# Key masking for the row maxima of later score pairs moved from the PE accumulation into the vector engine's max reduction

A Trainium2 kernel in raw Bass, reviewed for correctness before it was run.

## The reference

~~~python
import numpy as np
import jax
import jax.numpy as jnp
def _softmax(x, axis=-1):
    return jax.nn.softmax(x, axis=axis)
def _gelu(x):
    return jax.nn.gelu(x, approximate=True)
def _silu(x):
    return jax.nn.silu(x)
def _sigmoid(x):
    return jax.nn.sigmoid(x)
def _layernorm(x, axis=-1, eps=1e-05):
    m = jnp.mean(x, axis=axis, keepdims=True)
    v = jnp.var(x, axis=axis, keepdims=True)
    return (x - m) / jnp.sqrt(v + eps)
def _scatter_add(tgt, idx, src, axis=0):
    return tgt.at[idx].add(src)
def _segment_sum(src, seg, n):
    return jax.ops.segment_sum(src, seg, n)
kernel_name = 'mk_xattn_ffn_d1_seqx_r8_f5868a'
def setup_inputs(seed: int=0):
    np.random.seed(seed)
    _w = jnp.asarray
    def _rec_inputs():
        import jax
        import jax.numpy as jnp
        _rk = jax.random.key(seed)
        x = -0.0002928 + 1 * jax.random.normal(jax.random.fold_in(_rk, 1), (4, 256, 128), jnp.float32)
        _lenS = 256 - jax.random.randint(jax.random.fold_in(_rk, 7), (4,), 0, max(1, 256 // 4) + 1, jnp.int32)
        _lenS2 = 256 - jax.random.randint(jax.random.fold_in(_rk, 8), (4,), 0, max(1, 256 // 4) + 1, jnp.int32)
        _ctx_1024P = jax.random.normal(jax.random.fold_in(_rk, 11), (4, 16, 128), jnp.float32)
        _ctx_1024c = jax.random.dirichlet(jax.random.fold_in(_rk, 511), 0.3 * jnp.ones((16,), jnp.float32), (4, 256))
        _ctx_1024t = jnp.einsum('bsk,bkd->bsd', _ctx_1024c, _ctx_1024P)
        _ctx_1024t = _ctx_1024t * jax.lax.rsqrt(jnp.mean(jnp.square(_ctx_1024t)) + 1e-12) * 0.953939
        ctx_1024 = -1.39393e-06 + 0.999914 * (_ctx_1024t + 0.3 * jax.random.normal(jax.random.fold_in(_rk, 611), (4, 256, 128), jnp.float32))
        _validS = jnp.arange(256)[None, :] < _lenS[:, None]
        _validS2 = jnp.arange(256)[None, :] < _lenS2[:, None]
        _causal = jnp.tril(jnp.ones((256, 256), dtype=bool))
        mask_BxSxS2_ik0 = jnp.where(jnp.broadcast_to(_validS2[:, None, :], (4, 256, 256)), 0, 1).astype(jnp.int32)
        return (x, ctx_1024, mask_BxSxS2_ik0)
    x, ctx_1024, mask_BxSxS2_ik0 = _rec_inputs()
    def _L0_xattn_setup():
        import jax, jax.numpy as jnp
        import numpy as np
        D_MODEL = 128
        NUM_HEADS = 16
        D_K = D_MODEL // NUM_HEADS
        BATCH = 2
        SEQ = 256
        key = jax.random.key(seed)
        k = jax.random.split(key, 8)
        query = jax.random.normal(k[0], (BATCH, SEQ, D_MODEL), dtype=jnp.float32)
        key_t = jax.random.normal(k[1], (BATCH, SEQ, D_MODEL), dtype=jnp.float32)
        value = jax.random.normal(k[2], (BATCH, SEQ, D_MODEL), dtype=jnp.float32)
        mask = jnp.broadcast_to(jnp.tril(jnp.ones((SEQ, SEQ), dtype=jnp.int32)), (BATCH, SEQ, SEQ))
        scale = 1.0 / np.sqrt(D_MODEL)
        w_q = jax.random.normal(k[3], (D_MODEL, D_MODEL), dtype=jnp.float32) * scale
        w_k = jax.random.normal(k[4], (D_MODEL, D_MODEL), dtype=jnp.float32) * scale
        w_v = jax.random.normal(k[5], (D_MODEL, D_MODEL), dtype=jnp.float32) * scale
        w_o = jax.random.normal(k[6], (D_MODEL, D_MODEL), dtype=jnp.float32) * scale
        b_o = jnp.zeros((D_MODEL,), dtype=jnp.float32)
        return {'query': query, 'key': key_t, 'value': value, 'mask': mask, 'w_q': w_q, 'w_k': w_k, 'w_v': w_v, 'w_o': w_o, 'b_o': b_o}
    _L0_xattn_all = _L0_xattn_setup()
    _L0_xattn_in = {k: v for k, v in _L0_xattn_all.items() if k in ('w_q', 'w_k', 'w_v', 'w_o', 'b_o')}
    del _L0_xattn_all
    def _L0_ffn_setup():
        import jax, jax.numpy as jnp
        import numpy as np
        N_EXPERTS = 32
        TOP_K = 8
        N_GROUP = 4
        TOPK_GROUP = 2
        ROUTED_SCALING = 2.5
        def _gate(x, gate_w, gate_bias):
            T, E = (x.shape[0], gate_w.shape[0])
            logits = jnp.einsum('th,eh->te', x, gate_w)
            scores = jax.nn.sigmoid(logits)
            scores_choice = scores + gate_bias[None, :]
            grp = scores_choice.reshape(T, N_GROUP, E // N_GROUP)
            top2, _ = jax.lax.top_k(grp, 2)
            group_scores = top2.sum(-1)
            _, grp_idx = jax.lax.top_k(group_scores, TOPK_GROUP)
            group_mask = jax.nn.one_hot(grp_idx, N_GROUP, dtype=scores.dtype).sum(1)
            expert_mask = jnp.repeat(group_mask, E // N_GROUP, axis=1)
            masked = jnp.where(expert_mask > 0, scores_choice, 0.0)
            _, topk_idx = jax.lax.top_k(masked, TOP_K)
            topk_w = jnp.take_along_axis(scores, topk_idx, axis=1)
            topk_w = topk_w / (topk_w.sum(-1, keepdims=True) + 1e-20)
            topk_w = topk_w * ROUTED_SCALING
            return (topk_idx, topk_w)
        def _mlp(x, wg, wu, wd):
            return jnp.einsum('...i,hi->...h', jax.nn.silu(jnp.einsum('...h,ih->...i', x, wg)) * jnp.einsum('...h,ih->...i', x, wu), wd)
        key = jax.random.key(seed)
        ks = jax.random.split(key, 9)
        B, S, H, I = (2, 64, 128, 64)
        w = 0.02
        return {'hidden_states': jax.random.normal(ks[0], (B, S, H), jnp.float32), 'gate_w': jax.random.normal(ks[1], (N_EXPERTS, H), jnp.float32) * w, 'gate_bias': jax.random.normal(ks[2], (N_EXPERTS,), jnp.float32) * w, 'expert_gate': jax.random.normal(ks[3], (N_EXPERTS, I, H), jnp.float32) * w, 'expert_up': jax.random.normal(ks[4], (N_EXPERTS, I, H), jnp.float32) * w, 'expert_down': jax.random.normal(ks[5], (N_EXPERTS, H, I), jnp.float32) * w, 'shared_gate': jax.random.normal(ks[6], (2 * I, H), jnp.float32) * w, 'shared_up': jax.random.normal(ks[7], (2 * I, H), jnp.float32) * w, 'shared_down': jax.random.normal(ks[8], (H, 2 * I), jnp.float32) * w}
    _L0_ffn_all = _L0_ffn_setup()
    _L0_ffn_in = {k: v for k, v in _L0_ffn_all.items() if k in ('gate_w', 'gate_bias', 'expert_gate', 'expert_up', 'expert_down', 'shared_gate', 'shared_up', 'shared_down')}
    del _L0_ffn_all
    return {'x': x, 'ctx_1024': ctx_1024, 'mask_BxSxS2_ik0': mask_BxSxS2_ik0, 'L0_xattn_w_q': _L0_xattn_in['w_q'], 'L0_xattn_w_k': _L0_xattn_in['w_k'], 'L0_xattn_w_v': _L0_xattn_in['w_v'], 'L0_xattn_w_o': _L0_xattn_in['w_o'], 'L0_xattn_b_o': _L0_xattn_in['b_o'], 'L0_ffn_gate_w': _L0_ffn_in['gate_w'], 'L0_ffn_gate_bias': _L0_ffn_in['gate_bias'], 'L0_ffn_expert_gate': _L0_ffn_in['expert_gate'], 'L0_ffn_expert_up': _L0_ffn_in['expert_up'], 'L0_ffn_expert_down': _L0_ffn_in['expert_down'], 'L0_ffn_shared_gate': _L0_ffn_in['shared_gate'], 'L0_ffn_shared_up': _L0_ffn_in['shared_up'], 'L0_ffn_shared_down': _L0_ffn_in['shared_down']}
def reference(x, ctx_1024, mask_BxSxS2_ik0, L0_xattn_w_q, L0_xattn_w_k, L0_xattn_w_v, L0_xattn_w_o, L0_xattn_b_o, L0_ffn_gate_w, L0_ffn_gate_bias, L0_ffn_expert_gate, L0_ffn_expert_up, L0_ffn_expert_down, L0_ffn_shared_gate, L0_ffn_shared_up, L0_ffn_shared_down):
    import jax
    import jax.numpy as jnp
    def _L0_xattn_ref(query, key, value, mask, w_q, w_k, w_v, w_o, b_o):
        import jax, jax.numpy as jnp
        import numpy as np
        D_MODEL = 128
        NUM_HEADS = 16
        D_K = D_MODEL // NUM_HEADS
        BATCH = 2
        SEQ = 256
        b, s, _ = query.shape
        def split_heads(x):
            return x.reshape(b, s, NUM_HEADS, D_K).transpose(0, 2, 1, 3)
        Q = split_heads(query @ w_q.T)
        K = split_heads(key @ w_k.T)
        V = split_heads(value @ w_v.T)
        scores = jnp.einsum('bhqd,bhkd->bhqk', Q, K) / jnp.sqrt(jnp.asarray(D_K, dtype=Q.dtype))
        scores = jnp.where(mask[:, None, :, :] == 0, -1000000000.0, scores)
        attn = jax.nn.softmax(scores, axis=-1)
        out = jnp.einsum('bhqk,bhkd->bhqd', attn, V)
        out = out.transpose(0, 2, 1, 3).reshape(b, s, D_MODEL)
        return out @ w_o.T + b_o
    def _L0_ffn_ref(hidden_states, gate_w, gate_bias, expert_gate, expert_up, expert_down, shared_gate, shared_up, shared_down):
        import jax, jax.numpy as jnp
        import numpy as np
        N_EXPERTS = 32
        TOP_K = 8
        N_GROUP = 4
        TOPK_GROUP = 2
        ROUTED_SCALING = 2.5
        def _gate(x, gate_w, gate_bias):
            T, E = (x.shape[0], gate_w.shape[0])
            logits = jnp.einsum('th,eh->te', x, gate_w)
            scores = jax.nn.sigmoid(logits)
            scores_choice = scores + gate_bias[None, :]
            grp = scores_choice.reshape(T, N_GROUP, E // N_GROUP)
            top2, _ = jax.lax.top_k(grp, 2)
            group_scores = top2.sum(-1)
            _, grp_idx = jax.lax.top_k(group_scores, TOPK_GROUP)
            group_mask = jax.nn.one_hot(grp_idx, N_GROUP, dtype=scores.dtype).sum(1)
            expert_mask = jnp.repeat(group_mask, E // N_GROUP, axis=1)
            masked = jnp.where(expert_mask > 0, scores_choice, 0.0)
            _, topk_idx = jax.lax.top_k(masked, TOP_K)
            topk_w = jnp.take_along_axis(scores, topk_idx, axis=1)
            topk_w = topk_w / (topk_w.sum(-1, keepdims=True) + 1e-20)
            topk_w = topk_w * ROUTED_SCALING
            return (topk_idx, topk_w)
        def _mlp(x, wg, wu, wd):
            return jnp.einsum('...i,hi->...h', jax.nn.silu(jnp.einsum('...h,ih->...i', x, wg)) * jnp.einsum('...h,ih->...i', x, wu), wd)
        orig_shape = hidden_states.shape
        H = orig_shape[-1]
        residuals = hidden_states
        x = hidden_states.reshape(-1, H)
        topk_idx, topk_w = _gate(x, gate_w, gate_bias)
        g = jnp.einsum('th,eih->eti', x, expert_gate)
        u = jnp.einsum('th,eih->eti', x, expert_up)
        outs = jnp.einsum('eti,ehi->eth', jax.nn.silu(g) * u, expert_down)
        outs_t = jnp.transpose(outs, (1, 0, 2))
        gathered = jnp.take_along_axis(outs_t, topk_idx[:, :, None], axis=1)
        final = (gathered * topk_w[:, :, None]).sum(1)
        shared = _mlp(residuals, shared_gate, shared_up, shared_down)
        return final.reshape(orig_shape) + shared
    x = x + _L0_xattn_ref(_layernorm(x, axis=-1), ctx_1024, ctx_1024, mask_BxSxS2_ik0, L0_xattn_w_q, L0_xattn_w_k, L0_xattn_w_v, L0_xattn_w_o, L0_xattn_b_o)
    x = x + _L0_ffn_ref(_layernorm(x, axis=-1), L0_ffn_gate_w, L0_ffn_gate_bias, L0_ffn_expert_gate, L0_ffn_expert_up, L0_ffn_expert_down, L0_ffn_shared_gate, L0_ffn_shared_up, L0_ffn_shared_down)
    return x
_drawn_inputs = setup_inputs
def setup_inputs(seed=0):
    import zlib
    import numpy as np
    out = dict(_drawn_inputs(seed))
    spreads = {'L0_xattn_b_o': (0.0, 0.1)}
    factors = {'L0_ffn_gate_w': 8.0,
     'L0_ffn_gate_bias': 8.0,
     'L0_ffn_expert_gate': 8.0,
     'L0_ffn_expert_up': 8.0,
     'L0_ffn_expert_down': 8.0,
     'L0_ffn_shared_gate': 8.0,
     'L0_ffn_shared_up': 8.0,
     'L0_ffn_shared_down': 8.0}
    for name, (base, spread) in spreads.items():
        noise = np.random.default_rng([zlib.crc32(name.encode()), seed]).standard_normal(out[name].shape)
        drawn = base * np.exp(spread * noise) if base else spread * noise
        out[name] = jnp.asarray(drawn.astype(out[name].dtype))
    for name, factor in factors.items():
        out[name] = (out[name] * factor).astype(out[name].dtype)
    return out
~~~

## The kernel before

This version passed the check below.

Parts that the change does not touch are left out, as marked.

~~~python
from contextlib import ExitStack
import numpy as np
import concourse.bass as bass
from concourse import mybir
F32 = mybir.dt.float32
F32R = mybir.dt.float32r
BF16 = mybir.dt.bfloat16
I32 = mybir.dt.int32
ALU = mybir.AluOpType
ACT = mybir.ActivationFunctionType
AX = mybir.AxisListType
P = 128
B, S, D = 4, 256, 128
H, DK = 16, 8
T = B * S
NC = T // P
QC = S // P
PAIRS = H // 2
PARTS = 3
BLOCKS = 6
STACK = BLOCKS * DK
STACKM = STACK + PARTS
HALFP = P // 2
VW = 32
E, I = 32, 64
NG, GE = 4, 8
TOPK = 8
FF = E * I + 2 * I
NI = FF // P
HALF = T // 2
HC = HALF // P
MASKED = -float(2**30)
QSCALE = float(1.0 / np.sqrt(np.float32(DK)))
EPS = 1e-5
ROUTED_SCALING = 2.5
FILL = -3.0e38
TAKEN = 3.0e38
AHEAD = 12
SPANS = [(0, S), (S, S), (2 * S, 2 * S)]
def build(nc, x, ctxT, wqT, wkT, wvT, woT, bo, maskq, maskT, gwT, gbias, wgT, wuT, wdT,
          ident, identb, sel, ones, qk_dram, m_dram, outT):
    with ExitStack() as ctx:
        def sb(name, shape, dt):
            return ctx.enter_context(nc.sbuf_tensor(name, shape, dt))
        def psum(name, shape, dt=F32):
            return ctx.enter_context(nc.psum_tensor(name, shape, dt))
        def sem(name):
            return ctx.enter_context(nc.semaphore(name))
        x_sb = sb("x_sb", [P, NC, D], F32)
        xb_sb = x_sb
        bo_sb = sb("bo_sb", [P, D], F32)
        ctxT_sb = sb("ctxT_sb", [P, T], F32)
        wq_sb = sb("wq_sb", [P, P], F32)
        wk_sb = sb("wk_sb", [P, P], F32)
        wv_sb = sb("wv_sb", [P, P], F32)
        wo_sb = sb("wo_sb", [P, P], F32)
        id_sb = sb("id_sb", [P, P], F32)
        idb_sb = sb("idb_sb", [P, P], BF16)
        m_sb = sb("m_sb", [P, 2, B, QC, S], I32)
        mq_sb, mt_sb = m_sb[:, 0], m_sb[:, 1]
        biasq = sb("biasq", [P, B, QC, S], BF16)
        biast = sb("biast", [P, B, QC, S], BF16)
        top_bias = sb("top_bias", [P, NC], F32)
        any_key = sb("any_key", [P, NC], F32)
        stats = sb("stats", [P, NC, 6], F32)
        mean_var = sb("mean_var", [P, NC, 2], F32)
        vareps = sb("vareps", [P, NC], F32)
        rstd = sb("rstd", [P, NC], F32)
        rs = sb("rs", [P, NC], F32)
        minus_half = sb("minus_half", [P, NC], F32)
        xn = sb("xn", [P, NC, D], F32)
        xnT = sb("xnT", [P, T], F32)
        qp = sb("qp", [P, PARTS, T], BF16)
        kp = sb("kp", [P, PARTS, T], BF16)
        rest_q = sb("rest_q", [P, HALF], F32)
        rest_k = sb("rest_k", [P, HALF], F32)
        stack = sb("stack", [P, PAIRS, 2, T], BF16)
        vs = sb("vs", [P, NC, H, VW], F32)
        top = sb("top", [P, B, QC, H], F32)
        top_rest = sb("top_rest", [P, QC, H], F32)
        ntop = sb("ntop", [P, QC, PARTS, H], BF16)
        ntopT = sb("ntopT", [PARTS * H, 2, S], BF16)
        prob = sb("prob", [P, 4, 2, QC, S], F32)
        oT = sb("oT", [P, 2, S], F32)
        zinv = sb("zinv", [P, QC, H // 2], F32)
        o_sb = sb("o_sb", [P, NC, D], F32)
        onT = sb("onT", [P, S], F32)
        x1 = sb("x1", [P, NC, D], F32)
        stats2 = sb("stats2", [P, NC, 6], F32)
        mean_var2 = sb("mean_var2", [P, NC, 2], F32)
        vareps2 = sb("vareps2", [P, NC], F32)
        rstd2 = sb("rstd2", [P, NC], F32)
        xn2 = xn
        xh = sb("xh", [P, T], F32R)
        xl = sb("xl", [P, T], F32R)
        gw_sb = sb("gw_sb", [P, E], F32)
        gwh = sb("gwh", [P, E], F32R)
        gwl = sb("gwl", [P, E], F32R)
        gb_sb = sb("gb_sb", [P, E], F32)
        w_sb = sb("w_sb", [P, FF], F32)
        wgh = sb("wgh", [P, FF], F32R)
        wgl = sb("wgl", [P, FF], F32R)
        wuh = sb("wuh", [P, FF], F32R)
        wul = sb("wul", [P, FF], F32R)
        m_flat = m_sb[:, :, :, :, :].rearrange("p a b c k -> p (a b c k)")
        wd_sb = m_flat[:, 0:FF].bitcast(F32).rearrange("p (c d) -> p c d", d=D)
        sel_sb = m_flat[0:PARTS * E, FF:FF + (NI - 1) * P // 2].bitcast(BF16)
        eneg = sb("eneg", [E, T], F32)
        score = sb("score", [P, NC, E], F32)
        choice = sb("choice", [P, NC, E], F32)
        gtop = sb("gtop", [P, NC, NG, 8], F32)
        gscore = sb("gscore", [P, NC, 10], F32)
        gbest = sb("gbest", [P, NC, 8], F32)
        gtake = sb("gtake", [P, NC, 8], F32)
        gleft = sb("gleft", [P, NC, 10], F32)
        gmask = sb("gmask", [P, NC, NG], F32)
        cmask = sb("cmask", [P, NC, E], F32)
        ebest = sb("ebest", [P, NC, 8], F32)
        eleft = sb("eleft", [P, NC, E], F32)
        wsel = sb("wsel", [P, NC, E], F32)
        wsum = sb("wsum", [P, NC], F32)
        winv = sb("winv", [P, NC], F32)
        wfin = sb("wfin", [P, NC, E], F32)
        wrest = sb("wrest", [P, NC, E], F32)
        wparts = sb("wparts", [P, NC, PARTS, E], BF16)
        wT = sb("wT", [PARTS * E, T], BF16)
        prob_flat = prob[:, :, :, :, :].rearrange("p n j c q -> p (n j c q)")
        gate = prob_flat[:, 0:3 * HALF].rearrange("p (n t) -> p n t", n=3)
        gu = prob_flat[:, 3 * HALF:5 * HALF].rearrange("p (n t) -> p n t", n=2)
        hid = prob_flat[:, 5 * HALF:8 * HALF].rearrange("p (n t) -> p n t", n=3)
        yT = xnT
        s_ps = psum("s_ps", [P, 4, 512])
        t_ps = psum("t_ps", [P, 2, 512])
        o_ps = psum("o_ps", [P, 512])
        m_ps = psum("m_ps", [P, 512])
        m_psb = m_ps[:, :].bitcast(BF16)
        d_xrest, d_ctxrest = sem("loaded_x_rest"), sem("loaded_ctx_rest")
        d_x, d_wq, d_wk, d_wv, d_wo = (sem(f"loaded_{n}") for n in ("x", "wq", "wk", "wv", "wo"))
        d_ctx, d_id, d_idb, d_bo = (sem(f"loaded_{n}") for n in ("ctx", "ident", "identb", "bo"))
        d_mq = [sem(f"loaded_maskq{b}") for b in range(B)]
        d_mt = [sem(f"loaded_maskT{b}") for b in range(B)]
        d_gw, d_gb, d_wg, d_wu, d_wd, d_sel, d_ones = (sem(f"loaded_{n}") for n in ("gw", "gb", "wg", "wu", "wd", "sel", "ones"))
        q_out = [sem(f"q_parts_in_dram{i}") for i in range(len(SPANS))]
        k_out = [sem(f"k_parts_in_dram{i}") for i in range(len(SPANS))]
# ... lines 145 to 163 left out
        s_ready = sem("s_ready")
        top_ready = sem("top_ready")
        ntop_ready = sem("ntop_ready")
        ntopT_ready = sem("ntopT_ready")
# ... lines 168 to 206 left out
        def use(*key):
            return uses.index(tuple(key))
        pair_col = [(b, p) for b in range(B) for p in range(PAIRS)]
        NP = len(pair_col)
        def span_of(b):
            return min(b, 2)
        block = ctx.enter_context(nc.Block())
        @block.sync
# ... lines 215 to 276 left out
        def _(pool):
# ... lines 278 to 287 left out
            for b in range(2, B):
                pool.wait_ge(d_mq[b], 16)
                nc.gpsimd.tensor_scalar(biasq[:, b, :, :], mq_sb[:, b, :, :], 0.0, MASKED,
                                        ALU.is_equal, ALU.mult).then_inc(biasq_ready, 1)
            for b in range(B):
# ... lines 293 to 301 left out
            for c in range(NC):
                last = nc.gpsimd.tensor_tensor(xb_sb[:, c, :], x_sb[:, c, :], bo_sb[:, :], ALU.add)
            last.then_inc(bo_added, 1)
            pool.wait_ge(stack_in[len(SPANS) - 1], 32)
            pool.dma_start(w_sb[:, :], wgT).then_inc(d_wg, 16)
            pool.wait_ge(biasq_ready, B)
            pool.wait_ge(biast_ready, B)
            pool.dma_start(wd_sb[:, :, :], wdT.rearrange("(c p) d -> p c d", p=P)).then_inc(d_wd, 16)
            pool.dma_start(sel_sb, sel).then_inc(d_sel, 16)
            pool.wait_ge(d_gw, 16)
            nc.gpsimd.tensor_copy(gwh[:, :], gw_sb[:, :]).then_inc(gw_split, 1)
            pool.wait_ge(gw_split, 1)
            nc.gpsimd.tensor_tensor(gwl[:, :], gw_sb[:, :], gwh[:, :].bitcast(F32), ALU.subtract).then_inc(gw_split, 1)
            def rstd2_step(b):
                pool.wait_ge(var2_ready, b + 1)
                cs = slice(QC * b, QC * b + QC)
                nc.gpsimd.tensor_tensor(rstd2[:, cs], vareps2[:, cs], minus_half[:, cs], ALU.pow).then_inc(rstd2_ready, 1)
            for r, (hi, lo) in enumerate(((wgh, wgl), (wuh, wul))):
                pool.wait_ge(w_rounded, r + 1)
                nc.gpsimd.tensor_tensor(lo[:, :], w_sb[:, :], hi[:, :].bitcast(F32), ALU.subtract).then_inc(w_split, 1)
                if r == 0:
                    pool.wait_ge(w_split, 1)
                    pool.dma_start(w_sb[:, :], wuT).then_inc(d_wu, 16)
                    rstd2_step(0)
            for b in range(1, B):
                rstd2_step(b)
        @block.tensor
        def _(pe):
            def m_use(*key):
                n = use(*key)
                if n:
                    pe.wait_ge(m_read, n)
            def k_proj(i):
                t0, n = SPANS[i]
                if i:
                    pe.wait_ge(d_ctxrest, 16)
                    pe.wait_ge(k_rest, i)
                nc.tensor.matmul(t_ps[:, 0, 0:n], wk_sb[:, :], ctxT_sb[:, t0:t0 + n],
                                 start=True, stop=True).then_inc(k_ps, 1)
            def x_transposes(i):
                t0, n = SPANS[i]
                m_use("xnT", i)
                pe.wait_ge(xn_ready, (t0 + n) // P)
                for c in range(n // P):
                    last = nc.tensor.transpose(m_ps[:, c * P:(c + 1) * P], xn[:, t0 // P + c, :], id_sb[:, :])
                last.then_inc(m_written, 1)
            def q_proj(i):
                t0, n = SPANS[i]
                pe.wait_ge(xnT_ready, i + 1)
                if i:
                    pe.wait_ge(q_rest, i)
                nc.tensor.matmul(t_ps[:, 1, 0:n], wq_sb[:, :], xnT[:, t0:t0 + n],
                                 start=True, stop=True).then_inc(q_ps, 1)
            def v_proj(i):
                pe.wait_ge(v_ready if i else d_wv, i if i else 16)
                for c in range(4):
                    last = nc.tensor.matmul(o_ps[:, c * P:(c + 1) * P],
                                            ctxT_sb[:, (4 * i + c) * P:(4 * i + c + 1) * P], wv_sb[:, :],
                                            start=True, stop=True)
                last.then_inc(v_ps, 1)
            def scores(n):
                b, p = pair_col[n]
                t0 = b * S
                r = 2 * (n % 2)
                if n >= 2:
                    pe.wait_ge(top_ready, n - 1)
                if p == 0:
                    pe.wait_ge(biasq_ready, b + 1)
                    pe.wait_ge(stack_in[span_of(b)], 32)
                for j in range(2):
                    nc.tensor.matmul(s_ps[:, r + j, :], idb_sb[:, :], biasq[:, b, :, :],
                                     start=True, stop=False, skip_group_check=True)
                for c in range(QC):
                    for j in range(2):
                        rows = slice(HALFP * j, HALFP * j + STACK)
                        last = nc.tensor.matmul(s_ps[:, r + j, c * S:(c + 1) * S],
                                                stack[rows, p, 0, t0 + c * P:t0 + (c + 1) * P],
                                                stack[rows, p, 1, t0:t0 + S],
                                                start=False, stop=True, skip_group_check=True)
                last.then_inc(s_ready, 1)
            def scores_t(n):
                b, p = pair_col[n]
                t0 = b * S
                if n == 0:
                    pe.wait_ge(k_rest, len(SPANS))
                    pe.wait_ge(q_rest, len(SPANS))
                    pe.wait_ge(d_ones, 32)
                if p == 0:
                    pe.wait_ge(biast_ready, b + 1)
                    pe.wait_ge(m_in[b], 32)
                for j in range(2):
                    if n >= 1:
                        pe.wait_ge(p_ready, 2 * n - 1 + j)
                    nc.tensor.matmul(t_ps[:, j, :], idb_sb[:, :], biast[:, b, :, :],
                                     start=True, stop=False, skip_group_check=True)
                    rows = slice(HALFP * j, HALFP * j + STACKM)
                    for c in range(QC):
                        last = nc.tensor.matmul(t_ps[:, j, c * S:(c + 1) * S],
                                                stack[rows, p, 1, t0 + c * P:t0 + (c + 1) * P],
                                                stack[rows, p, 0, t0:t0 + S],
                                                start=False, stop=True, skip_group_check=True)
                    last.then_inc(t_ready, 1)
            def pv(q):
                b, g = divmod(q, 4)
                pe.wait_ge(p_ready, 4 * q + 4)
                if q == 0:
                    pe.wait_ge(v_ready, 2)
                    pe.wait_ge(pool_set, 2)
                if q >= 2 and q % 2 == 0:
                    pe.wait_ge(oT_ready, q // 2)
                for c in range(QC):
                    for j in range(4):
                        n = 2 * q + j // 2
                        last = nc.tensor.matmul(o_ps[32 * j:32 * j + VW, (g % 2) * S:(g % 2 + 1) * S],
                                                vs[:, QC * b + c, 4 * g + j, :],
                                                prob[:, n % 4, j % 2, c, :],
                                                start=(c == 0), stop=(c == QC - 1))
                last.then_inc(pv_done, 1)
            def ntop_transpose(b):
                m_use("ntop", b)
                pe.wait_ge(ntop_ready, b + 1)
                for c in range(QC):
                    last = nc.tensor.transpose(m_psb[0:PARTS * H, c * P:(c + 1) * P], ntop[:, c, :, :], idb_sb[:, :])
                last.then_inc(m_written, 1)
            def o_transpose(b, half):
                m_use("o", b, half)
                pe.wait_ge(oT_ready, 2 * b + half + 1)
                for c in range(QC):
                    for g in range(2):
                        last = nc.tensor.transpose(m_ps[:, (2 * c + g) * P:(2 * c + g + 1) * P],
                                                   oT[:, g, c * P:(c + 1) * P], id_sb[:, :])
                last.then_inc(m_written, 1)
            def on_transpose(b):
                m_use("on", b)
                pe.wait_ge(o_ready, 2 * b + 2)
                for c in range(QC):
                    last = nc.tensor.transpose(m_ps[:, c * P:(c + 1) * P], o_sb[:, QC * b + c, :], id_sb[:, :])
                last.then_inc(m_written, 1)
            def out_proj(b):
                m_use("proj", b)
                pe.wait_ge(onT_ready, b + 1)
                if b == 0:
                    pe.wait_ge(d_wo, 16)
                for c in range(QC):
                    last = nc.tensor.matmul(m_ps[:, c * P:(c + 1) * P], onT[:, c * P:(c + 1) * P], wo_sb[:, :],
                                            start=True, stop=True)
                last.then_inc(m_written, 1)
            def xn2_transpose(b):
# ... lines 450 to 454 left out
            def logits(b):
# ... lines 456 to 460 left out
                out = m_ps[0:E, 0:S]
                nc.tensor.matmul(out, gwh[:, :], xh[:, t], start=True, stop=False)
                nc.tensor.matmul(out, gwh[:, :], xl[:, t], start=False, stop=False)
                nc.tensor.matmul(out, gwl[:, :], xh[:, t], start=False, stop=True).then_inc(m_written, 1)
            def eneg_transpose(f):
                m_use("eneg", f)
# ... lines 467 to 478 left out
            def y_bank(f):
                return o_ps if f == 0 else m_ps
            def residual(f):
                if f == 0:
                    pe.wait_ge(oT_ready, 2 * B)
                else:
                    m_use("wT", 1)
                    pe.wait_ge(m_read, use("wT", 1) + 1)
                pe.wait_ge(x1_ready, 2 * f + 2)
                for c in range(HC):
                    nc.tensor.matmul(y_bank(f)[:, c * P:(c + 1) * P], x1[:, HC * f + c, :], id_sb[:, :],
                                     start=(c == 0), stop=False, skip_group_check=True)
            def gate_up(f, i):
                k = f * NI + i
# ... lines 493 to 496 left out
                if k == 0:
                    pe.wait_ge(top_ready, NP)
                    pe.wait_ge(p_ready, 2 * NP)
                    pe.wait_ge(w_split, 2)
                    pe.wait_ge(d_sel, 16)
                for r, (hi, lo, ready, free) in enumerate(((wgh, wgl, g_ready, gate_ready),
                                                           (wuh, wul, u_ready, gu_ready))):
                    if k >= 2:
                        pe.wait_ge(free, k - 1)
                    out = s_ps[:, 2 * r + k % 2, :]
                    nc.tensor.matmul(out, hi[:, w], xh[:, t], start=True, stop=False)
                    nc.tensor.matmul(out, hi[:, w], xl[:, t], start=False, stop=False)
                    nc.tensor.matmul(out, lo[:, w], xh[:, t], start=False, stop=True).then_inc(ready, 1)
                if i < NI - 1:
                    if i == 0:
# ... lines 512 to 514 left out
                    nc.tensor.matmul(t_ps[:, k % 2, :], sel_sb[:, w], wT[:, t],
                                     start=True, stop=True).then_inc(wb_ready, 1)
            def down(f, i):
                k = f * NI + i
# ... lines 519 to 521 left out
                nc.tensor.matmul(y_bank(f)[:, :], wd_sb[:, i, :], hid[:, k % 3, :],
                                 start=False, stop=(i == NI - 1), skip_group_check=True).then_inc(down_done, 1)
            pe.wait_ge(d_wk, 16)
            pe.wait_ge(d_ctx, 16)
# ... lines 526 to 535 left out
            pe.wait_ge(d_idb, 16)
            for n in range(AHEAD):
                scores(n)
                if n == PAIRS + 1:
# ... lines 540 to 543 left out
            for n in range(NP):
                b, p = pair_col[n]
                if n + AHEAD < NP:
                    scores(n + AHEAD)
                scores_t(n)
                if n >= 2 and n % 2 == 0:
                    pv(n // 2 - 1)
                if (b, p) == (B - 1, 0):
                    eneg_transpose(0)
                if b >= 1 and p == 1:
                    o_transpose(b - 1, 1)
                if b >= 1 and p == 2:
                    on_transpose(b - 1)
                if b >= 1 and p == 3:
                    out_proj(b - 1)
                if p == 4 and b + 1 < B:
                    ntop_transpose(b + 1)
                if p == 5:
                    o_transpose(b, 0)
                if b >= 1 and p == 6:
                    xn2_transpose(b - 1)
                if b >= 1 and p == 7:
                    logits(b - 1)
            w_transpose(0)
# ... lines 568 to 572 left out
            for f in range(2):
                if f == 1:
                    residual(1)
                for i in range(NI + 1):
                    if i < NI:
                        gate_up(f, i)
                    if i >= 1:
                        down(f, i - 1)
                    if f == 0 and i in steps:
                        steps[i]()
        @block.scalar
        def _(act):
# ... lines 585 to 643 left out
            def silu(f, i):
                k = f * NI + i
                act.wait_ge(g_ready, k + 1)
                if k >= 3:
                    act.wait_ge(gu_ready, k - 2)
                nc.scalar.activation(gate[:, k % 3, :], s_ps[:, k % 2, :], ACT.Silu).then_inc(gate_ready, 1)
            def y_copy(f):
                act.wait_ge(down_done, (f + 1) * NI)
                bank = o_ps if f == 0 else m_ps
                nc.scalar.activation(yT[:, f * HALF:(f + 1) * HALF], bank[:, :], ACT.Copy).then_inc(yT_ready, 1)
            def k_high_part(i):
# ... lines 655 to 683 left out
            for n in range(NP):
                b, p = pair_col[n]
                exp(n)
                if n >= 4 and n % 4 == 0:
                    oT_copy(n // 4 - 1)
                if n == 6:
                    w_high(0)
                if n == 12:
                    w_high(1)
                if b >= 1 and p == 2:
                    onT_copy(b - 1)
                if p == 4 and b + 1 < B:
                    ntopT_copy(b + 1)
                if b >= 1 and p == 6:
                    xh_copy(b - 1)
                if b >= 1 and p == 7:
                    eneg_step(b - 1)
            wT_copy(0)
            oT_copy(NP // 4 - 1)
            steps = {2: lambda: onT_copy(B - 1), 6: lambda: xh_copy(B - 1), 7: lambda: eneg_step(B - 1),
                     NI - 1: lambda: wT_copy(1)}
            for f in range(2):
                for i in range(NI):
                    silu(f, i)
                    if f == 0 and i in steps:
                        steps[i]()
                y_copy(f)
        @block.vector
        def _(dve):
            chain = [0]
            def link(ins):
                chain[0] += 1
                ins.then_inc(dve_step, 1)
                dve.wait_ge(dve_step, chain[0])
            def bias_q(b):
                dve.wait_ge(d_mq[b], 16)
                link(nc.vector.tensor_scalar(biasq[:, b, :, :], mq_sb[:, b, :, :], 0.0, MASKED,
                                             ALU.is_equal, ALU.mult))
                dve.sem_inc(biasq_ready, 1)
            def keys_left(b):
                if b >= 2:
                    dve.wait_ge(biasq_ready, b + 1)
                cs = slice(QC * b, QC * b + QC)
                link(nc.vector.tensor_reduce(top_bias[:, cs], biasq[:, b, :, :], AX.X, ALU.max))
                link(nc.vector.tensor_scalar(any_key[:, cs], top_bias[:, cs], MASKED, None, ALU.is_gt))
            def moments(a, e, src, st, mv, ve, ready):
                for c in range(a, e):
                    last = nc.vector.bn_stats(st[:, c, :], src[:, c, :])
                link(last)
                for c in range(a, e):
                    last = nc.vector.bn_aggr(mv[:, c, :], st[:, c, :])
                link(last)
                nc.vector.tensor_scalar(ve[:, a:e], mv[:, a:e, 1], EPS, None, ALU.add).then_inc(ready, 1)
            def normalise(i):
                a, e = SPANS[i][0] // P, sum(SPANS[i]) // P
                dve.wait_ge(rstd_ready, min(i, 1) + 1)
                link(nc.vector.tensor_tensor(rs[:, a:e], rstd[:, a:e], any_key[:, a:e], ALU.mult))
                for c in range(a, e):
                    nc.vector.tensor_scalar(xn[:, c, :], x_sb[:, c, :], mean_var[:, c, 0:1], rs[:, c:c + 1],
                                            ALU.subtract, ALU.mult).then_inc(xn_ready, 1)
            def rest_step(i, bank, parts, high, rest_ready, rest, scale):
                t0, n = SPANS[i]
                dve.wait_ge(high, 2 * i + 1)
                nc.vector.scalar_tensor_tensor(out=rest[:, 0:n], in0=t_ps[:, bank, 0:n], scalar=scale,
                                               in1=parts[:, 0, t0:t0 + n], op0=ALU.mult,
                                               op1=ALU.subtract).then_inc(rest_ready, 1)
            def low_step(i, parts, high, rest_ready, rest, low):
                t0, n = SPANS[i]
                dve.wait_ge(high, 2 * i + 2)
                dve.wait_ge(rest_ready, i + 1)
                nc.vector.tensor_tensor(parts[:, 2, t0:t0 + n], rest[:, 0:n], parts[:, 1, t0:t0 + n],
                                        ALU.subtract).then_inc(low, 1)
            def row_max(n):
                b, p = pair_col[n]
                r = 2 * (n % 2)
                dve.wait_ge(s_ready, n + 1)
                nc.vector.tensor_reduce(top[:, b, :, 2 * p:2 * p + 2].rearrange("q c j -> q j c"),
                                        s_ps[:, r:r + 2, :].rearrange("q j (c k) -> q j c k", c=QC),
                                        AX.X, ALU.max).then_inc(top_ready, 1)
            def minus_top(b):
                dve.wait_ge(top_ready, PAIRS * (b + 1))
                if b >= 1:
                    dve.wait_ge(m_written, use("ntop", b - 1) + 1)
                link(nc.vector.tensor_scalar(ntop[:, :, 0, :], top[:, b, :, :], -1.0, None, ALU.mult))
                link(nc.vector.scalar_tensor_tensor(out=top_rest[:, :, :], in0=top[:, b, :, :], scalar=-1.0,
                                                    in1=ntop[:, :, 0, :], op0=ALU.mult, op1=ALU.subtract))
                link(nc.vector.tensor_copy(ntop[:, :, 1, :], top_rest[:, :, :]))
                nc.vector.tensor_tensor(ntop[:, :, 2, :], top_rest[:, :, :], ntop[:, :, 1, :],
                                        ALU.subtract).then_inc(ntop_ready, 1)
            def divide(b, half):
                n = use("o", b, half)
                dve.wait_ge(m_written, n + 1)
                src = m_ps[:, :].rearrange("q (c h w) -> q c h w", c=QC, w=VW)
                link(nc.vector.reciprocal(zinv[:, :, :], src[:, :, :, DK]))
                dst = o_sb[:, QC * b:QC * b + QC, half * D // 2:(half + 1) * D // 2]
                link(nc.vector.tensor_tensor(dst.rearrange("q c (h d) -> q c h d", d=DK), src[:, :, :, 0:DK],
                                             zinv[:, :, :].unsqueeze(3).broadcast_to([P, QC, H // 2, DK]), ALU.mult))
                dve.sem_inc(m_read, 1)
                dve.sem_inc(o_ready, 1)
            def x1_add(b):
                dve.wait_ge(m_written, use("proj", b) + 1)
                if b == 0:
                    dve.wait_ge(bo_added, 1)
                cs = slice(QC * b, QC * b + QC)
                link(nc.vector.tensor_tensor(x1[:, cs, :], m_ps[:, 0:S].rearrange("p (c d) -> p c d", c=QC),
                                             xb_sb[:, cs, :], ALU.add))
                dve.sem_inc(m_read, 1)
                dve.sem_inc(x1_ready, 1)
            def x1_moments(b):
                moments(QC * b, QC * b + QC, x1, stats2, mean_var2, vareps2, var2_ready)
            def normalise2(b):
                dve.wait_ge(rstd2_ready, b + 1)
                for c in range(QC * b, QC * b + QC):
                    last = nc.vector.tensor_scalar(xn2[:, c, :], x1[:, c, :], mean_var2[:, c, 0:1],
                                                   rstd2[:, c:c + 1], ALU.subtract, ALU.mult)
                last.then_inc(xn2_ready, 1)
            def xl_step(b):
                dve.wait_ge(xh_ready, b + 1)
                t = slice(b * S, (b + 1) * S)
                link(nc.vector.tensor_tensor(xl[:, t], m_ps[:, 0:S], xh[:, t].bitcast(F32), ALU.subtract))
                dve.sem_inc(m_read, 1)
                dve.sem_inc(xl_ready, 1)
            def routing(f):
                cs = slice(HC * f, HC * f + HC)
                chunks = range(HC * f, HC * f + HC)
                def scores_step():
                    dve.wait_ge(m_written, use("eneg", f) + 1)
                    if f == 0:
                        dve.wait_ge(d_gb, 16)
                        dve.wait_ge(pool_set, 2)
                    link(nc.vector.tensor_scalar(wfin[:, cs, :], m_ps[:, 0:HC * E].rearrange("p (c e) -> p c e", c=HC),
                                                 1.0, None, ALU.add))
                    dve.sem_inc(m_read, 1)
                    link(nc.vector.reciprocal(score[:, cs, :], wfin[:, cs, :]))
                    link(nc.vector.tensor_tensor(choice[:, cs, :], score[:, cs, :],
                                                 gb_sb[:, :].unsqueeze(1).broadcast_to([P, HC, E]), ALU.add))
                def best_of_groups():
                    for c in chunks:
                        for g in range(NG):
                            last = nc.vector.max(gtop[:, c, g, :], choice[:, c, g * GE:(g + 1) * GE])
                    link(last)
                def group_scores():
                    link(nc.vector.tensor_tensor(gscore[:, cs, 0:NG], gtop[:, cs, :, 0], gtop[:, cs, :, 1], ALU.add))
                    for c in chunks:
                        last = nc.vector.max(gbest[:, c, :], gscore[:, c, :])
                    link(last)
                    link(nc.vector.tensor_copy(gtake[:, cs, 0:2], gbest[:, cs, 0:2]))
# ... lines 831 to 838 left out
                def chosen_experts():
                    for c in chunks:
                        last = nc.vector.max(ebest[:, c, :], cmask[:, c, :])
                    link(last)
                    for c in chunks:
                        last = nc.vector.match_replace(eleft[:, c, :], ebest[:, c, :], cmask[:, c, :], TAKEN)
                    link(last)
                def chosen_scores():
                    link(nc.vector.scalar_tensor_tensor(out=wsel[:, cs, :], in0=eleft[:, cs, :], scalar=TAKEN,
                                                        in1=score[:, cs, :], op0=ALU.is_equal, op1=ALU.mult))
                    link(nc.vector.tensor_reduce(wsum[:, cs], wsel[:, cs, :], AX.X, ALU.add))
                    link(nc.vector.tensor_scalar(wsum[:, cs], wsum[:, cs], 1e-20, None, ALU.add))
                    link(nc.vector.reciprocal(winv[:, cs], wsum[:, cs]))
                def weights():
# ... lines 853 to 857 left out
                def weight_parts():
                    link(nc.vector.tensor_copy(wparts[:, cs, 1, :], wrest[:, cs, :]))
                    nc.vector.tensor_tensor(wparts[:, cs, 2, :], wrest[:, cs, :], wparts[:, cs, 1, :],
                                            ALU.subtract).then_inc(wparts_ready, 1)
                return [scores_step, best_of_groups, group_scores, chosen_groups, chosen_experts, chosen_scores,
                        weights, weight_parts]
            def hidden(f, i):
# ... lines 865 to 869 left out
                routed = i < NI - 1
                dst = gu[:, k % 2, :] if routed else hid[:, k % 3, :]
                nc.vector.tensor_tensor(dst, s_ps[:, 2 + k % 2, :], gate[:, k % 3, :], ALU.mult).then_inc(gu_ready, 1)
                dve.wait_ge(gu_ready, k + 1)
                if not routed:
                    dve.sem_inc(hid_ready, 1)
                    return
                dve.wait_ge(wb_ready, f * (NI - 1) + i + 1)
                nc.vector.tensor_tensor(hid[:, k % 3, :], t_ps[:, k % 2, :], gu[:, k % 2, :], ALU.mult).then_inc(hid_ready, 1)
# ... lines 879 to 918 left out
            for n in range(NP):
                b, p = pair_col[n]
                if n + AHEAD < NP:
                    row_max(n + AHEAD)
                    if (n + AHEAD) % PAIRS == PAIRS - 1:
                        minus_top((n + AHEAD) // PAIRS)
                if b >= 1 and p == 1:
                    divide(b - 1, 1)
                if b >= 1 and p == 3:
                    x1_add(b - 1)
                    x1_moments(b - 1)
                if b >= 1 and p == 5:
                    normalise2(b - 1)
                if p == 5:
                    divide(b, 0)
                if b >= 1 and p == 6:
                    xl_step(b - 1)
                if b == B - 1:
# ... lines 937 to 941 left out
            for f in range(2):
                for i in range(NI):
                    if f == 0 and i in steps:
                        steps[i]()
                    hidden(f, i)
_OUT = "outT"
def kernel(**inputs):
# ... lines 949 to 953 left out
    def by_feature(w):
        return w.reshape(PAIRS, 2, DK, D).transpose(3, 2, 1, 0).reshape(D, D)
    select = np.zeros((PARTS, E, NI - 1, 2, I), bf)
    for i in range(NI - 1):
# ... lines 958 to 980 left out
    arrays = {f"in_{k}": np.ascontiguousarray(v) for k, v in arrays.items()}
    nc = bacc.Bacc("TRN2", target_bir_lowering=False, num_devices=1)
    args = [nc.dram_tensor(k, v.shape, mybir.dt.from_np(v.dtype), kind="ExternalInput").ap()
            for k, v in arrays.items()]
    scratch = [nc.dram_tensor("qk_blocks", [BLOCKS, P, 2, T], BF16, kind="Internal").ap(),
               nc.dram_tensor("maxima", [B, PARTS * H, S], BF16, kind="Internal").ap()]
    out = nc.dram_tensor(_OUT, [D, T], F32, kind="ExternalOutput").ap()
    build(nc, *args, *scratch, out)
    r = run_bass_kernel_spmd(nc, [arrays], core_ids=[0])
    return r.results[0][_OUT].T.reshape(B, S, D)
~~~

## The change

For score pairs from number `AHEAD` on, the tensor engine no longer preloads the mask bias into the score banks with identity matmuls. The vector engine instead adds `biasq` and takes the row maximum in one fused `tensor_tensor_reduce` per head and query chunk, throwing the masked scores away into a small bf16 scratch. This takes two full-width matmuls per pair off the tensor engine in the steady loop. The first twelve pairs, run before that loop, keep the old path.

~~~diff
--- before.py
+++ after.py
@@ -75,8 +75,9 @@
         rest_q = sb("rest_q", [P, HALF], F32)
         rest_k = sb("rest_k", [P, HALF], F32)
         stack = sb("stack", [P, PAIRS, 2, T], BF16)
         vs = sb("vs", [P, NC, H, VW], F32)
+        masked_s = sb("masked_s", [P, S], BF16)
         top = sb("top", [P, B, QC, H], F32)
         top_rest = sb("top_rest", [P, QC, H], F32)
         ntop = sb("ntop", [P, QC, PARTS, H], BF16)
         ntopT = sb("ntopT", [PARTS * H, 2, S], BF16)
@@ -367,18 +368,19 @@
                     pe.wait_ge(top_ready, n - 1)
                 if p == 0:
                     pe.wait_ge(biasq_ready, b + 1)
                     pe.wait_ge(stack_in[span_of(b)], 32)
-                for j in range(2):
+                masked = n < AHEAD
+                for j in range(2 if masked else 0):
                     nc.tensor.matmul(s_ps[:, r + j, :], idb_sb[:, :], biasq[:, b, :, :],
                                      start=True, stop=False, skip_group_check=True)
                 for c in range(QC):
                     for j in range(2):
                         rows = slice(HALFP * j, HALFP * j + STACK)
                         last = nc.tensor.matmul(s_ps[:, r + j, c * S:(c + 1) * S],
                                                 stack[rows, p, 0, t0 + c * P:t0 + (c + 1) * P],
                                                 stack[rows, p, 1, t0:t0 + S],
-                                                start=False, stop=True, skip_group_check=True)
+                                                start=not masked and c == 0, stop=True, skip_group_check=True)
                 last.then_inc(s_ready, 1)
             def scores_t(n):
                 b, p = pair_col[n]
                 t0 = b * S
@@ -756,8 +758,16 @@
             def row_max(n):
                 b, p = pair_col[n]
                 r = 2 * (n % 2)
                 dve.wait_ge(s_ready, n + 1)
+                if n >= AHEAD:
+                    for j in range(2):
+                        for c in range(QC):
+                            last = nc.vector.tensor_tensor_reduce(
+                                masked_s[:, :], s_ps[:, r + j, c * S:(c + 1) * S], biasq[:, b, c, :], 1.0, -3.0e38,
+                                ALU.add, ALU.max, top[:, b, c, 2 * p + j:2 * p + j + 1])
+                    last.then_inc(top_ready, 1)
+                    return
                 nc.vector.tensor_reduce(top[:, b, :, 2 * p:2 * p + 2].rearrange("q c j -> q j c"),
                                         s_ps[:, r:r + 2, :].rearrange("q j (c k) -> q j c k", c=QC),
                                         AX.X, ALU.max).then_inc(top_ready, 1)
             def minus_top(b):
~~~

## The check

The check is the build for the chip, then a run in the instruction-level simulator with its race detector on. The run must end, and the outputs must be finite and agree with the reference within bounds. The ways it can end:

A. it passes
B. a data race: two accesses to the same memory (SBUF, PSUM or DRAM) that nothing orders, a PSUM bank conflict among them
C. a semaphore race: a wait that different increments can meet, or an increment or clear that is not ordered with a wait and can change what the wait sees
D. deadlock or hang: instructions wait on each other for ever, whether the build finds the cycle, the simulator stops, or the run times out
E. NaN or inf turns up in an output or on the way
F. wrong values: finite, but they differ from the reference by more than the check allows
G. a read of memory that was never written or still holds another tile's data, or an access out of bounds
H. the build refuses the kernel: no space, an operand or instruction that the hardware rules do not allow, or a check of the builder such as low-precision accumulation
I. the chip stops the program with an error

## The review, before the run

**PSUM written-bits in `s_ps`.** Without the bias matmul, the data matmuls must open the bank themselves. `start=not masked and c == 0` parses as `(not masked) and (c == 0)`. For each bank `r + j`, the c=0 matmul clears and writes columns 0..255. The c=1 matmul then writes columns 256..511 with start False.

The Trainium skill's PSUM page says a starting matmul clears the bits of the whole 2 KiB bank on the quadrants it writes. Here M is 128, so all four quadrants are cleared. The c=1 matmul therefore overwrites, and no stale score from pair n-2 is added. `residual` already uses the same idiom, with `start=(c == 0)` over four column blocks of a used bank, and it passed. For n < 12 `masked` is true, every data matmul has start False, and nothing changes.

**Path agreement.** `scores` switches on `n < AHEAD` and `row_max` on `n >= AHEAD`. No pair is masked twice or left unmasked.

**Indices.** The old bias matmul put `biasq[q, b, c, k]` at bank column c*S+k. The new code pairs `s_ps[:, r + j, c * S:(c + 1) * S]` with `biasq[:, b, c, :]`, both [128, 256]. The result goes to `top[:, b, c, 2p+j]`, the element that the old rearranged output filled. `scores_t` keeps its own `biast` bias, so the probabilities stay masked.

**`biasq` read by the vector engine.** Batch 1 is written by the vector engine and linked. Batches 2 and 3 come from Pool. PE still executes `pe.wait_ge(biasq_ready, b + 1)` at p == 0, and `row_max` waits `s_ready` n+1, so Pool, PE and DVE are chained. `biasq` is never written again.

**`s_ps` reuse.** `scores(n)` waits `top_ready` n-1, which means pair n-2 has been reduced. Only the last of the four reductions increments, so the count is still one per pair and 32 in all. In-order completion covers the other three, as `normalise2` already relies on for `xn2_ready`. `minus_top` waits 8(b+1) and `gate_up` waits `NP`, both still exact. No wait was added, so no cycle appears.

**`masked_s`.** This deserves the least trust. Four consecutive reductions, and every later trip, write the same 256 columns, with no semaphore between the four. No instruction reads the scratch, and only the vector engine writes it. The remaining hazard is write-after-write within one in-order queue. The `link` calls guard read-after-write, the hazard the skill's VectorE page measures as unsafe, and none exists here. A detector that rejected any overlapping same-engine write would stop at this line. The visible code has no other unlinked overwrite on this engine to settle the matter.

**The instruction.** One input is in PSUM and one in SBUF, both starting at partition 0, so the one-PSUM-input rule holds. Mixed fp32 and bf16 inputs already occur in `rest_step`. The output is bf16, but the accumulated value lands in fp32 `top`, and the reduction is a max. The positional order is scale 1.0, initial -3.0e38, add, max, then the [P, 1] accumulator. That order looks deliberate, but no earlier use confirms it.

**Space.** Summing the listed tensors gives about 209,856 bytes per partition. The scratch adds 512, for 210,368 against roughly 212,992 usable. PSUM stays at eight banks.

**Numerics.** Lengths run from 192 to 256. For unmasked keys score + 0 is exact, and masked keys sit near -2^30. The maximum is only a softmax shift, so a small rounding of it would cancel. All values are finite in bf16.

Chances: A 0.72, B 0.11, C 0.01, D 0.01, E 0.02, F 0.03, G 0.01, H 0.08, I 0.01.

Forecast: A

## The result

The version failed with a data race.

~~~text
RaceCondition: Single-core race (core 0)
WRITE(masked_s) without proper synchronization with prior op WRITE(masked_s) which is DVE instruction #68, but this WRITE is only synchronized with DVE instructions through #66.
Prior Instruction I-1959 : DVE TENSOR_TENSOR_REDUCE_ADD_MAX wait:S[s_ready]>=13 out=[dt.bfloat16@masked_s_set:[[256, 128], [1, 256]], dt.float32@top_set+40:[[128, 128], [1, 1]]] in=[dt.float32@s_ps_set:[[2048, 128], [1, 256]], dt.bfloat16@biasq_set+512:[[2048, 128], [1, 256]], -300000000000000000000000000000000000000, 1] isa_opcode=174 verify=True op_name=TENSOR_TENSOR_REDUCE_ADD_MAX rd1_en=True subdim=0 shape=CustomDveShape.TTSS imm2=0.0 row=1 perf_max=0 stateful=False 
Current Instruction I-1960 : DVE TENSOR_TENSOR_REDUCE_ADD_MAX out=[dt.bfloat16@masked_s_set:[[256, 128], [1, 256]], dt.float32@top_set+56:[[128, 128], [1, 1]]] in=[dt.float32@s_ps_set+256:[[2048, 128], [1, 256]], dt.bfloat16@biasq_set+768:[[2048, 128], [1, 256]], -300000000000000000000000000000000000000, 1] isa_opcode=174 verify=True op_name=TENSOR_TENSOR_REDUCE_ADD_MAX rd1_en=True subdim=0 shape=CustomDveShape.TTSS imm2=0.0 row=1 perf_max=0 stateful=False 
~~~

## The repair

A later version passed the same check. Against the failing version:

~~~diff
--- before.py
+++ after.py
@@ -68,21 +68,22 @@
         rstd = sb("rstd", [P, NC], F32)
         rs = sb("rs", [P, NC], F32)
         minus_half = sb("minus_half", [P, NC], F32)
         xn = sb("xn", [P, NC, D], F32)
         xnT = sb("xnT", [P, T], F32)
         qp = sb("qp", [P, PARTS, T], BF16)
         kp = sb("kp", [P, PARTS, T], BF16)
         rest_q = sb("rest_q", [P, HALF], F32)
         rest_k = sb("rest_k", [P, HALF], F32)
+        sums = [t[:, :].bitcast(BF16).rearrange("p (j c k) -> p j c k", j=2, c=QC)
+                for t in (rest_q, rest_k)]
         stack = sb("stack", [P, PAIRS, 2, T], BF16)
         vs = sb("vs", [P, NC, H, VW], F32)
-        masked_s = sb("masked_s", [P, S], BF16)
         top = sb("top", [P, B, QC, H], F32)
         top_rest = sb("top_rest", [P, QC, H], F32)
         ntop = sb("ntop", [P, QC, PARTS, H], BF16)
         ntopT = sb("ntopT", [PARTS * H, 2, S], BF16)
         prob = sb("prob", [P, 4, 2, QC, S], F32)
         oT = sb("oT", [P, 2, S], F32)
         zinv = sb("zinv", [P, QC, H // 2], F32)
         o_sb = sb("o_sb", [P, NC, D], F32)
         onT = sb("onT", [P, S], F32)
@@ -754,22 +755,23 @@
                 dve.wait_ge(high, 2 * i + 2)
                 dve.wait_ge(rest_ready, i + 1)
                 nc.vector.tensor_tensor(parts[:, 2, t0:t0 + n], rest[:, 0:n], parts[:, 1, t0:t0 + n],
                                         ALU.subtract).then_inc(low, 1)
             def row_max(n):
                 b, p = pair_col[n]
                 r = 2 * (n % 2)
                 dve.wait_ge(s_ready, n + 1)
                 if n >= AHEAD:
+                    dve.wait_ge(top_ready, n - 1)
                     for j in range(2):
                         for c in range(QC):
                             last = nc.vector.tensor_tensor_reduce(
-                                masked_s[:, :], s_ps[:, r + j, c * S:(c + 1) * S], biasq[:, b, c, :], 1.0, -3.0e38,
+                                sums[n % 2][:, j, c, :], s_ps[:, r + j, c * S:(c + 1) * S], biasq[:, b, c, :], 1.0, -3.0e38,
                                 ALU.add, ALU.max, top[:, b, c, 2 * p + j:2 * p + j + 1])
                     last.then_inc(top_ready, 1)
                     return
                 nc.vector.tensor_reduce(top[:, b, :, 2 * p:2 * p + 2].rearrange("q c j -> q j c"),
                                         s_ps[:, r:r + 2, :].rearrange("q j (c k) -> q j c k", c=QC),
                                         AX.X, ALU.max).then_inc(top_ready, 1)
             def minus_top(b):
                 dve.wait_ge(top_ready, PAIRS * (b + 1))
                 if b >= 1:
~~~

## Which parts matter

Each of these was run through the same check:

- only the part of the repair at lines 763 to 763 (from `for j in range(2):`) of the failing version: failed with a data race, as before
- the repair without its part at lines 763 to 763 (from `for j in range(2):`) of the failing version: passed the check

## Why

**The fault.** The new branch of `row_max` runs four fused reductions per pair. Each writes its full result to the same place:

- `masked_s[:, :]` is the output for every `j` and `c`.
- `last.then_inc(top_ready, 1)` is the only increment, placed after all four.
- No `link` and no `dve.wait_ge` stands between one reduction and the next.

So four writes go to the same 256 bf16 columns with nothing that the race detector counts as order.

**The message.** The prior instruction waits `s_ready>=13`, so n = 12, the first pair with `n >= AHEAD`. That pair has b = 1 and p = 4. A row of `top` is B·QC·H, so `top[:, 1, 0, 8]` lies at 32 + 0 + 8 = 40, the printed `top_set+40`. The next reduction, j = 0 and c = 1, lies at 32 + 16 + 8 = 56, the printed `top_set+56`. The `biasq` offsets 512 and 768 agree. The tool therefore stopped at the first two reductions of the first trip that takes the branch.

The current write is "only synchronized with DVE instructions through #66", while the prior write is #68. `scores(12)` waits `top_ready` ≥ 11, so `s_ready` 13 proves that pair 10 has been reduced, not pair 11. That fits pair 10 as #66, pair 11 as #67 and the first new reduction as #68. Lines left out prevent an independent count.

**What removes it.** The repair replaces `masked_s` with `sums[n % 2][:, j, c, :]`. Each `sums` entry is 1024 bf16 columns, cut into four blocks of 256, so the four reductions of a pair write disjoint bytes. `n % 2` keeps adjacent pairs apart. This cures the overlap; it does not hide it.

**What does not.** The added `dve.wait_ge(top_ready, n - 1)` is not needed:

- Alone, it still fails with a data race. It speaks of pair n-2 and orders nothing within a pair.
- The repair without it passes.

Reuse of `sums[n % 2]` two pairs later is already ordered. `scores(n)` runs `pe.wait_ge(top_ready, n - 1)` before its matmuls, and `row_max(n)` waits for their `s_ready`. Pair n-2 is therefore finished before pair n writes.

Putting the scratch in `rest_q` and `rest_k` concerns space, not order. Those tensors hold 4096 bytes per partition together. A new tensor of eight blocks would bring the listed total to 209,856 + 4096 = 213,952, above about 212,992. That build was not run. The printed code does not fully show that the projection residues have been used by n = 12: the scores of batch 1 wait for `stack_in` of span 1, and the calls of `rest_step` and `low_step` for span 2 stand in lines left out. The repaired version passed with the race detector on.

**Other fixes.** A `link` on each reduction over the single `masked_s` would order every write, at the price of a wait per reduction; not run. One set of four blocks without `n % 2` would leave pairs n and n-1 unordered wherever no wait that covers pair n-1 falls between them; not run.

**Not settled.** The failing run shows only the first pair of writes. That the other reductions would also be reported follows from the code. The passing repair keeps the `start` expression, the `tensor_tensor_reduce` arguments other than the scratch output, and the `biasq` indexing, so those are cleared.

## On a chip

Probably no harm, and only the checker objects: nothing reads `masked_s`, and each reduction puts its maximum in its own column of `top`, so the order in which the scratch writes land cannot change an output. This rests on the code; the Trainium skill's VectorE page measures same-engine read-after-write as unsafe and gives no measurement for two writes.

## The review in hindsight

The review found the right line, named it as deserving the least trust, and still forecast a pass. The step that went wrong is "The remaining hazard is write-after-write within one in-order queue." The sentence is true as written, but the forecast took issue order and the absence of a reader to be enough, and gave a data race only 0.11. But the race detector asks whether accesses to the same memory are ordered, not whether a wrong value results.

It then said "The visible code has no other unlinked overwrite on this engine to settle the matter." That absence was itself the evidence. Where the printed code issues vector instructions in a row with only the last one signalled, as in `moments`, `normalise2`, `best_of_groups` and `chosen_experts`, each writes its own slice `c` or `g`. The buffers `zinv`, `top_rest` and `gu`, which are written again, have a `link` or a `wait_ge` after the earlier write. The new loop is the only visible run of unsignalled vector writes to one address, so it broke the pattern under which the previous version passed.

Most of the rest held. The zero-region argument, the indices, the `top_ready` counts and the argument order all survive in the version that passed.

## What to carry to other kernels

When a vector instruction has a throwaway output, treat that output as a buffer like any other: list its writers and find a wait or an explicit drain between each two that write the same bytes. This race detector reports two writes from the vector engine to the same bytes with no wait or explicit drain between them even when nothing reads them, and a semaphore on the last of a group orders nothing inside the group. Give each unsignalled write its own slice, and name the wait that covers the reuse of that slice. Before adding a new wait for that reuse, check whether the chain through the other engine already supplies it, as `top_ready` and `s_ready` did here.
